# A change to a kernel

A Trainium2 kernel in raw Bass. Each change is traced through the code before it is run; then its result is given, and at the end why.

## The inputs

From the reference program:

~~~python
kernel_name = 'mk_gnn_preln_d4_gnn_r32_7aa908'
~~~

The reference program's inputs, by name, type and shape:

~~~text
x: float32 [1024, 128]
src: int32 [16384]
dst: int32 [16384]
edge_weight: float32 [16384]
L0_gnn_Wm1: float32 [256, 256]
L0_gnn_bm1: float32 [256]
L0_gnn_Wm2: float32 [256, 256]
L0_gnn_bm2: float32 [256]
L0_gnn_Wn1: float32 [512, 512]
L0_gnn_bn1: float32 [512]
L0_gnn_Wn2: float32 [512, 128]
L0_gnn_bn2: float32 [128]
L1_gnn_W0: float32 [128, 128]
L1_gnn_a_src0: float32 [4, 32]
L1_gnn_a_dst0: float32 [4, 32]
L1_gnn_b0: float32 [128]
L1_gnn_W1: float32 [128, 128]
L1_gnn_a_src1: float32 [4, 32]
L1_gnn_a_dst1: float32 [4, 32]
L1_gnn_b1: float32 [128]
L1_gnn_W2: float32 [128, 128]
L1_gnn_a_src2: float32 [4, 32]
L1_gnn_a_dst2: float32 [4, 32]
L1_gnn_b2: float32 [128]
L1_gnn_ln0_g: float32 [128]
L1_gnn_ln0_b: float32 [128]
L1_gnn_ln1_g: float32 [128]
L1_gnn_ln1_b: float32 [128]
L2_gnn_W: float32 [128, 128]
L2_gnn_b: float32 [128]
L3_gnn_W1: float32 [128, 128]
L3_gnn_b1: float32 [128]
L3_gnn_W2: float32 [128, 128]
L3_gnn_b2: float32 [128]
~~~

## The kernel

This version passes the check below. Parts that the changes do not touch are left out, as marked.

~~~python
from contextlib import ExitStack
import concourse.bass as bass
from concourse import mybir
from concourse.alu_op_type import AluOpType as ALU
P = 128
N, E, D = 1024, 16384, 128
NB = N // P
T = E // P
F2 = 2 * D
PAIR = 2 * P
NPAIR = E // PAIR + NB
NCH = 2 * NPAIR
NASK = NPAIR + 4
HEADS, C = 4, 32
CAP = 10
LN_EPS = 1e-5
SLOPE = 0.2
FRAC = 1.0 / 1024.0
FAR = -1e30
BANK = 512
fp32, bf16, fp16 = mybir.dt.float32, mybir.dt.bfloat16, mybir.dt.float16
i32, u32, i16 = mybir.dt.int32, mybir.dt.uint32, mybir.dt.int16
ACT = mybir.ActivationFunctionType
AX = mybir.AxisListType
class Chain:
    def __init__(self, eng, sem):
        self.eng, self.sem, self.count, self.base = eng, sem, 0, 0
    def __call__(self, ins):
        ins.then_inc(self.sem, 1)
        self.count += 1
        self.eng.wait_ge(self.sem, self.base + self.count)
def gnn_kernel(nc, I, out):
    ctx = ExitStack()
    with ctx:
        sems = {}
        def S(name):
            if name not in sems:
                sems[name] = ctx.enter_context(nc.semaphore(name))
            return sems[name]
        def sb(name, shape, dt=fp32):
            return ctx.enter_context(nc.sbuf_tensor(name, shape, dt))
        PS = ctx.enter_context(nc.psum_tensor("PS", [P, 8 * BANK], fp32))
        def bank(k, n=1):
            return PS[:, k * BANK:(k + n) * BANK]
        pid = sb("pid", [P, 1])
        iota = sb("iota", [P, NCH])
        early = sb("early", [P, 2, 2 * F2])
        iotaN = early[:, 0, :].bitcast(fp16)
        ident = sb("ident", [P, P])
        before = sb("before", [P, P])
        beforeb = sb("beforeb", [P, P], bf16)
# ... lines 52 to 55 left out
        CT = sb("CT", [P, NB, N])
# ... lines 57 to 81 left out
        BT = sb("BT", [P, NB, N])
        bflat = BT[:].rearrange("p b n -> p (b n)")
        PQ = bflat[:, NB * N // 2:NB * N].rearrange("p (b t f) -> p b t f", b=NB, t=2)
        Esim = bflat[:, 0:NB * N // 2].rearrange("p (b n) -> p b n", b=NB)
        H = cflat[:, 0:N].rearrange("p (b t) -> p b t", b=NB)
# ... lines 87 to 94 left out
        RING = 4
# ... lines 96 to 98 left out
        KV = cflat[:, 3 * N:3 * N + RING * 2 * NCH].rearrange("p (r k c) -> p r k c", r=RING, k=2)
# ... lines 100 to 121 left out
        G = sb("G", [P, 2, 2, 2, F2])
        edge = sb("edge", [P, 2, 2 * F2])
        MS = edge[:, 0, :].rearrange("p (k f) -> p k f", k=2)
# ... lines 125 to 132 left out
        DROW = N + P
        OHd = sb("OHd", [P, 2 * 2 * DROW], bf16)
        onehot = lambda slot, k: OHs[:, bass.ds(slot * PAIR + k * P, P)]
        part_of = lambda slot, k, j: OHe[:, bass.ds(slot * 3 * PAIR + (3 * k + j) * P, P)]
        counted = lambda slot, k: OHc[:, bass.ds(slot * PAIR + k * P, P)]
        towards = lambda slot, k: OHd[:, bass.ds(slot * 2 * DROW + k * DROW, N)]
        rank = sb("rank", [P, 2])
        keepv = sb("keepv", [P, 2])
# ... lines 141 to 144 left out
        cntf = sb("cntf", [P, N])
        zeros = hn[:, 0:NB // 2, :].rearrange("p b f -> p (b f)").bitcast(bf16)
        Ptab = nc.dram_tensor("Ptab", [N, F2], fp32, kind="Internal").ap()
        Qtab = nc.dram_tensor("Qtab", [N, F2], fp32, kind="Internal").ap()
        SKT = sb("SKT", [P, NB, N], bf16)
        SKT32 = SKT[:].rearrange("p b n -> p (b n)").bitcast(fp32)
        Wn1 = SKT32[:, 0:2 * N].rearrange("p (k n) -> p k n", k=4)
        Wn2 = hn[:, NB // 2:NB, :]
        bn1 = sb("bn1", [P, 4])
        bn2 = sb("bn2", [P, D])
        gflat = G[:].rearrange("p s t k f -> p (s t k f)")
        catT = [gflat[:, 0:N], gflat[:, N:2 * N], hnT[:]]
        n1T = [SKT32[:, 2 * N:3 * N], SKT32[:, 3 * N:4 * N], Crow[:, 2, :], Crow[:, 3, :]]
        SK = sb("SK", [P, NB, N], bf16)
        Wg = early[:, 1, :].rearrange("p (k n) -> p k n", k=4)
        WgT = sb("WgT", [P, 4, D])
        acol = sb("acol", [P, 3, 2])
        headm = sb("headm", [P, HEADS])
        Acols = sb("Acols", [P, 3, 2 * HEADS])
        EXT = D + 2 * HEADS
        Wx = sb("Wx", [P, 3, EXT])
        bg = sb("bg", [P, 3, D])
        lng = sb("lng", [P, 2])
        lnb = sb("lnb", [P, 2])
        identb = sb("identb", [P, P], bf16)
        HX = sb("HX", [P, NB, HEADS, C + 1])
        AL = sb("AL", [P, NB, 2 * HEADS])
        Sx = sb("Sx", [P, NB, HEADS])
        Aall = sb("Aall", [P, NB, HEADS])
        nmr = sb("nmr", [P, NB])
        s2n = sb("s2n", [P, NB, HEADS])
        s8 = sb("s8", [P, NB, HEADS])
        s2 = sb("s2", [P, NB, HEADS])
        rden = sb("rden", [P, NB])
        mask = SKT
        far = sb("far", [P, 1])
        RINGS = 3
        TT = [early[:].rearrange("p i f -> p (i f)"), late[:].rearrange("p i f -> p (i f)"),
              Ur[:].rearrange("p b f -> p (b f)")[:, 0:N]]
        Eb = [cntf[:], hnT[:], Wm[:].rearrange("p w k f -> p (w k f)")]
        EC = [G[:, i, :, :, :].rearrange("p t k f -> p (t k f)") for i in range(2)]\
            + [edge[:].rearrange("p i f -> p (i f)")]
        junk = [hots[:], scratch[:].rearrange("p i f -> p (i f)").bitcast(bf16)]
        UNITS = HEADS * NB
        Srow = lambda hd: 0 if hd == 0 else 6
        Arow = lambda hd: 2 + 2 * (hd % 2)
        on_dve = lambda n: n >= UNITS - NB and n % 2 == 1
        POOLED = sum(not on_dve(n) for n in range(UNITS))
        pooled = lambda n: sum(not on_dve(m) for m in range(n))
        held = lambda n: n - pooled(n)
        OT = OHd[:].bitcast(fp32)[0:C + 1, 0:N]
        Y = hn
        b2 = sb("b2", [P, D])
        W3 = sb("W3", [P, 2, D])
        b31 = sb("b31", [P, 1])
        b32 = sb("b32", [P, D])
        HP = msum[:].rearrange("p i n -> p (i n)").bitcast(bf16)[:, 0:3 * NB * D].rearrange("p (k b f) -> p k b f", k=3, f=D)
        cnt = sb("cnt", [P, NB])
        none = sb("none", [P, NB])
        alone = sqj[:].bitcast(bf16).rearrange("p (i n) -> p i n", i=2)
        zT = TT[0]
        block = ctx.enter_context(nc.Block())
        @block.sync
        def _(eng):
            eng.dma_start(x[:], I["x"].rearrange("(b p) f -> p b f", p=P)).then_inc(S("x_loaded"), 16)
            eng.dma_start(srci[:], I["src"].rearrange("(p t) -> p t", t=T)).then_inc(S("edges_loaded"), 16)
            eng.dma_start(dsti[:], I["dst"].rearrange("(p t) -> p t", t=T)).then_inc(S("edges_loaded"), 16)
            eng.dma_start(ew, I["edge_weight"].rearrange("(p t) -> p t", t=T)).then_inc(S("edges_loaded"), 16)
            eng.dma_start(Wm1[:], I["L0_gnn_Wm1"].rearrange("(k p) n -> p k n", p=P)).then_inc(S("wm_loaded"), 16)
            eng.dma_start(Wm2[:], I["L0_gnn_Wm2"].rearrange("(k p) n -> p k n", p=P)).then_inc(S("wm_loaded"), 16)
            eng.dma_start(bm1[:], I["L0_gnn_bm1"].partition_broadcast(P)).then_inc(S("wm_loaded"), 16)
            eng.dma_start(bm2[:], I["L0_gnn_bm2"].rearrange("(a n) -> a n", a=1)).then_inc(S("wm_loaded"), 16)
            for l in range(3):
                eng.dma_start(Wg[:, l, :], I[f"L1_gnn_W{l}"]).then_inc(S("wg_loaded"), 16)
                for i, a in enumerate(("src", "dst")):
                    eng.dma_start(acol[:, l, i:i + 1], I[f"L1_gnn_a_{a}{l}"].rearrange("h (c o) -> (h c) o", o=1))\
                       .then_inc(S("wg_loaded"), 16)
                eng.dma_start(bg[:, l, :], I[f"L1_gnn_b{l}"].partition_broadcast(P)).then_inc(S("wg_loaded"), 16)
            for l in range(2):
                eng.dma_start(lng[:, l:l + 1], I[f"L1_gnn_ln{l}_g"].rearrange("(p o) -> p o", o=1))\
                   .then_inc(S("wg_loaded"), 16)
                eng.dma_start(lnb[:, l:l + 1], I[f"L1_gnn_ln{l}_b"].rearrange("(p o) -> p o", o=1))\
                   .then_inc(S("wg_loaded"), 16)
            eng.dma_start(Wg[:, 3, :], I["L2_gnn_W"]).then_inc(S("wg_loaded"), 16)
            eng.wait_ge(S("PQ_ready"), NB)
            eng.dma_start(Ptab.rearrange("(b p) f -> p b f", p=P), PQ[:, :, 0, :]).then_inc(S("tables_stored"), 16)
            eng.dma_start(Qtab.rearrange("(b p) f -> p b f", p=P), PQ[:, :, 1, :]).then_inc(S("tables_stored"), 16)
            eng.wait_ge(S("tables_stored"), 32)
            eng.dma_start(Wn1, I["L0_gnn_Wn1"].rearrange("(k p) n -> p k n", p=P)).then_inc(S("wn_loaded"), 16)
            eng.wait_ge(S("hn_Tp"), 1)
            eng.dma_start(Wn2, I["L0_gnn_Wn2"].rearrange("(k p) n -> p k n", p=P)).then_inc(S("wn_loaded"), 16)
            for k in range(4):
                eng.dma_start(bn1[:, k:k + 1], I["L0_gnn_bn1"][k * P:(k + 1) * P].rearrange("(p o) -> p o", o=1))\
                   .then_inc(S("wn_loaded"), 16)
            eng.dma_start(bn2[:], I["L0_gnn_bn2"].partition_broadcast(P)).then_inc(S("wn_loaded"), 16)
            eng.dma_start(b2[:], I["L2_gnn_b"].partition_broadcast(P)).then_inc(S("w3_loaded"), 16)
            eng.dma_start(W3[:, 0, :], I["L3_gnn_W1"]).then_inc(S("w3_loaded"), 16)
            eng.dma_start(W3[:, 1, :], I["L3_gnn_W2"]).then_inc(S("w3_loaded"), 16)
            eng.dma_start(b31[:], I["L3_gnn_b1"].rearrange("(p o) -> p o", o=1)).then_inc(S("w3_loaded"), 16)
            eng.dma_start(b32[:], I["L3_gnn_b2"].partition_broadcast(P)).then_inc(S("w3_loaded"), 16)
            for i in range(2):
                eng.wait_ge(S("x_final"), i + 1)
                half = slice(i * NB // 2, (i + 1) * NB // 2)
                eng.dma_start(out.rearrange("(b p) f -> p b f", p=P)[:, half, :], x[:, half, :]).then_inc(S("stored"), 16)
            eng.wait_ge(S("stored"), 32)
# ... lines 250 to 264 left out
            def rows(s, t, k):
                g.indirect_dma_start(
                    out=G[:, s, t, k, :], out_offset=None, in_=(Ptab, Qtab)[t],
                    in_offset=bass.IndirectOffsetOnAxis(ap=stg[:, s, 2 * t + k:2 * t + k + 1], axis=0),
                ).then_inc(S(f"slot{s}_landed"), 16)
            def gather(i, s):
                eng.wait_ge(S("stg_ready"), 2 * i + s + 1)
                eng.wait_ge(S("msg_ready"), 2 * i - 1 + s)
                g.sem_inc(S("pairs_asked"), 1)
                rows(s, 0, 0)
                rows(s, 0, 1)
                rows(s, 1, 0)
                eng.wait_ge(S(f"slot{1 - s}_landed"), 64 * i + 64 * s)
                g.sem_inc(S("gathered"), 1)
                rows(s, 1, 1)
# ... lines 280 to 320 left out
        def _(eng):
            a = nc.scalar
            def layernorm(k):
                eng.wait_ge(S(f"{k}_var"), 1)
                a.activation(sd[:], ve[:], ACT.Sqrt).then_inc(S(f"{k}_sd"), 1)
# ... lines 326 to 331 left out
            eng.wait_ge(S("ln0_Tp"), 1)
            a.activation(hT[:], bank(0, 2), ACT.Copy).then_inc(S("ln0_hT"), 1)
            for b in range(NB):
                eng.wait_ge(S("PQ_done"), b + 1)
                a.activation(PQ[:, b, :, :].rearrange("p t f -> p (t f)"), bank(2 + b % 2), ACT.Copy)\
                    .then_inc(S("PQ_ready"), 1)
            eng.wait_ge(S("norms_inverted"), 1)
            for b in range(NB):
                a.activation(hn[:, b, :], h[:, b, 0:D], ACT.Copy, scale=nrm[:, b:b + 1]).then_inc(S("hn_ready"), 1)
            eng.wait_ge(S("hn_Tp"), 1)
            a.activation(hnT[:], bank(0, 2), ACT.Copy).then_inc(S("hnT_ready"), 1)
            for b in range(NB):
                eng.wait_ge(S("sim_done"), b + 1)
                a.activation(Esim[:, b, :], bank(2 + b % 2), ACT.Exp).then_inc(S("esim_ready"), 1)
            for b in range(NB):
                eng.wait_ge(S("u_done"), b + 1)
                a.activation(Ur[:, b, :], bank(b % 2)[:, 0:D + 1], ACT.Copy).then_inc(S("u_ready"), 1)
            eng.wait_ge(S("WgT_done"), 1)
            a.activation(WgT[:].rearrange("p l f -> p (l f)"), bank(4), ACT.Copy).then_inc(S("WgT_ready"), 1)
            a.activation(Wx[:, :, 0:D], Wg[:, 0:3, :], ACT.Copy).then_inc(S("Wx_ready"), 1)
            eng.wait_ge(S("Wa_done"), 1)
            a.activation(Wx[:, :, D:EXT], bank(4)[:, 0:3 * 2 * HEADS].rearrange("p (l c) -> p l c", l=3), ACT.Copy)\
                .then_inc(S("Wx_ready"), 1)
            eng.wait_ge(S("rden_ready"), 1)
            for b in range(NB):
                a.activation(Ur[:, b, 0:D], Ur[:, b, 0:D], ACT.Copy, scale=rden[:, b:b + 1]).then_inc(S("att_ready"), 1)
            eng.wait_ge(S("catT_done"), 1)
            a.activation(catT[2], bank(0, 2), ACT.Copy).then_inc(S("catT_ready"), 1)
            eng.wait_ge(S("wn_loaded"), 16 * 7)
            for i in range(6):
                m, half = divmod(i, 2)
                eng.wait_ge(S("part_done"), i + 1)
                a.activation(n1T[m][:, half * BANK:(half + 1) * BANK], bank((2, 3, 4, 6)[i % 4]), ACT.Identity,
                             bias=bn1[:, m:m + 1]).then_inc(S("part_ready"), 1)
            eng.wait_ge(S("tabs"), 1)
            eng.wait_ge(S("weights_split"), 1)
            eng.wait_ge(S("t_done"), 1)
            def scaled_onehots(g, slot):
                a.sem_inc(S("act_step"), 1)
                for k in range(2):
                    for j in range(3):
                        last = a.activation(part_of(slot, k, j), onehot(slot, k), ACT.Copy,
                                            scale=sew[:, j, bass.ds(2 * g + k, 1)])
                last.then_inc(S("scaled_ready"), 1)
            def first_layer():
                a.activation(m1T[:].rearrange("p k e -> p (k e)"), bank(6), ACT.Relu).then_inc(S("m1_ready"), 1)
            def second_layer(slot):
                a.sem_inc(S("act_step"), 1)
                a.activation(m2s[:, bass.ds(slot * 2 * F2, 2 * F2)], bank(7), ACT.Relu).then_inc(S("m2_ready"), 1)
            def widened(slot):
                a.sem_inc(S("act_step"), 1)
                a.activation(OHs32, OHs[:, bass.ds(slot * PAIR, PAIR)], ACT.Copy).then_inc(S("wide_ready"), 1)
            first_layer()
            widened(0)
            for k in range(2):
                for j in range(3):
                    last = a.activation(part_of(0, k, j), onehot(0, k), ACT.Copy, scale=sew[:, j, k:k + 1])
            last.then_inc(S("scaled_ready"), 1)
            eng.wait_ge(S("m2_done"), 1)
# ... lines 391 to 393 left out
            with eng.Fori(0, NB) as b:
# ... lines 395 to 408 left out
                eng.wait_ge(S("pair_done"), end + 1)
                a.activation(BT[:, bass.ds(b, 1), :].rearrange("p o n -> p (o n)"), bank(2, 2), ACT.Copy)\
                    .then_inc(S("weights_out"), 1)
                eng.wait_ge(S("pair_done"), end + 1)
                a.activation(msumN[:, bass.ds(b, 1), :].rearrange("p o f -> p (o f)"), bank(4)[:, 0:F2], ACT.Copy)\
                    .then_inc(S("msum_out"), 1)
            eng.wait_ge(S("gathers_over"), 1)
            for half in range(2):
                for c in range(2):
                    eng.wait_ge(S("msumT_done"), 2 * half + c + 1)
                    a.activation(catT[c][:, half * BANK:(half + 1) * BANK], bank(2 * half + c), ACT.Copy)\
                        .then_inc(S("msumT_out"), 1)
            eng.wait_ge(S("kept_out"), NB)
            for i in range(8):
                m, half = divmod(i, 2)
                to = n1T[m][:, half * BANK:(half + 1) * BANK]
                if m < 3:
                    eng.wait_ge(S("n1_summed"), i + 1)
                    a.activation(to, to, ACT.Relu).then_inc(S("n1_ready"), 1)
                else:
                    eng.wait_ge(S("n1_done"), i + 1)
                    a.activation(to, bank(6 + i % 2), ACT.Relu, bias=bn1[:, m:m + 1]).then_inc(S("n1_ready"), 1)
                if i:
                    eng.wait_ge(S("kept_counts"), i)
                a.activation(hots[:], SK[:, i, :], ACT.Copy, scale=1.0 / FRAC, accum_out=cnt[:, i:i + 1])\
                    .then_inc(S("kept_counts"), 1)
            def masked(i):
                eng.wait_ge(S("maskT_done"), i + 1)
                a.activation(mask[:, i, :], bank(2 + i).bitcast(bf16), ACT.Relu, bias=far[:], scale=FAR)\
                    .then_inc(S("mask_act"), 1)
            def to_gat(k, gain, shift):
                eng.wait_ge(S(f"{k}_scaled"), 1)
                for b in range(NB // 2, NB):
                    a.activation(h[:, b, 0:D], (x if k == "ln1" else Y)[:, b, :], ACT.Identity, bias=nmr[:, b:b + 1],
                                 scale=rstd[:, b:b + 1]).then_inc(S("normed_act"), 1)
                for half in range(2):
                    eng.wait_ge(S(f"{k}_Tp"), half + 1)
                    a.activation(hT[:, half * BANK:(half + 1) * BANK], bank(half), ACT.Relu, bias=shift, scale=gain)\
                        .then_inc(S(f"{k}_hT"), 1)
            for i in range(4):
                masked(i)
            layernorm("ln1")
            masked(4)
            to_gat("ln1", 1.0, 0.0)
            for l in range(3):
                def distances(hd):
                    eng.wait_ge(S("gat_rowD_done"), HEADS * l + hd + 1)
                    a.activation(Crow[:, hd, :], bank(2 if hd == 0 else 4, 2), ACT.Copy, scale=SLOPE - 1.0)\
                        .then_inc(S("gat_rowC"), 1)
                distances(0)
                for i, nb in enumerate((3, 3, 2)):
                    eng.wait_ge(S("gat_ext_done"), 2 * l + 1 + i // 2)
                    ext = bank((4, 5, 2)[i])[:, 0:nb * EXT].rearrange("p (b c) -> p b c", c=EXT)
                    a.activation(AL[:, 3 * i:3 * i + nb, :], ext[:, :, D:EXT], ACT.Copy)
                    a.activation(HX[:, 3 * i:3 * i + nb, :, 0:C], ext[:, :, 0:D].rearrange("p b (h c) -> p b h c", c=C),
                                 ACT.Copy).then_inc(S("gat_ext"), 1)
                distances(1)
                def sums_out(hd):
                    if hd:
                        eng.wait_ge(S("sumsT"), (HEADS - 1) * l + hd)
                    eng.wait_ge(S("gat_pv_half"), HEADS * l + hd + 1)
                    a.activation(OT[:, 0:BANK], bank(0)[0:C + 1, :], ACT.Copy).then_inc(S("sums"), 1)
                    eng.wait_ge(S("gat_pv"), UNITS * l + NB * (hd + 1))
                    a.activation(OT[:, BANK:N], bank(1)[0:C + 1, :], ACT.Copy).then_inc(S("sums"), 1)
                for n in range(UNITS):
                    hd, j = divmod(n, NB)
                    eng.wait_ge(S("gat_tt"), UNITS * l + n + 1)
                    if on_dve(n):
                        if held(n):
                            eng.wait_ge(S("gat_ec_dve"), (UNITS - POOLED) * l + held(n))
                        a.activation(bank(6, 2), TT[n % RINGS], ACT.Exp, bias=s2[:, j, hd:hd + 1])\
                            .then_inc(S("gat_exp_dve"), 1)
                    else:
                        if pooled(n) >= RINGS:
                            eng.wait_ge(S("gat_ec"), POOLED * l + pooled(n) - RINGS + 1)
                        a.activation(Eb[pooled(n) % RINGS], TT[n % RINGS], ACT.Relu, bias=s2n[:, j, hd:hd + 1], scale=-1.0)\
                            .then_inc(S("gat_bounded"), 1)
                        eng.wait_ge(S("gat_bounded"), POOLED * l + pooled(n) + 1)
                        a.activation(Eb[pooled(n) % RINGS], Eb[pooled(n) % RINGS], ACT.Exp, bias=1.0, scale=-1.0)\
                            .then_inc(S("gat_exp"), 1)
                    if hd and j == 1:
                        sums_out(hd - 1)
                    if n in (0, 3):
                        distances(2 if n == 0 else 3)
                sums_out(HEADS - 1)
                if l < 2:
                    layernorm(f"ln{l + 2}")
                    to_gat(f"ln{l + 2}", lng[:, l:l + 1], lnb[:, l:l + 1])
            def kept_transposed(b):
                eng.wait_ge(S("SKT_done"), b + 1)
                a.activation(SKT[:, :, b * P:(b + 1) * P],
                             bank((2, 3, 6, 7)[b % 4]).bitcast(bf16).rearrange("p (j n) -> p j n", j=NB), ACT.Copy,
                             scale=1.0 / FRAC).then_inc(S("SKT_ready"), 1)
            def rectified(k):
                eng.wait_ge(S(f"{k}_scaled"), 1)
                for b in range(NB):
                    a.activation(h[:, b, 0:D], x[:, b, :], ACT.Relu, bias=nmr[:, b:b + 1], scale=rstd[:, b:b + 1])\
                        .then_inc(S(f"{k}_h"), 1)
            eng.wait_ge(S("gat_smax"), 3 * UNITS)
            for b in range(4):
                kept_transposed(b)
            layernorm("ln4")
            for b in range(4, NB):
                kept_transposed(b)
            rectified("ln4")
            eng.wait_ge(S("mean_done"), 1)
            a.activation(hT[:, 0:BANK], bank(4), ACT.Copy).then_inc(S("agg_hT_act"), 1)
            layernorm("ln5")
            rectified("ln5")
            eng.wait_ge(S("w3_loaded"), 80)
            for half in range(2):
                eng.wait_ge(S("wsum_done"), half + 1)
                a.activation(hT[:, half * BANK:(half + 1) * BANK], bank(4 + half), ACT.Copy).then_inc(S("wsum_ready"), 1)
                eng.wait_ge(S("z_done"), half + 1)
                a.activation(zT[:, half * BANK:(half + 1) * BANK], bank(6 + half), ACT.Relu, bias=b31[:])\
                    .then_inc(S("z_ready"), 1)
        @block.vector
        def _(eng):
            v = nc.vector
            link = Chain(eng, S("vector_chain"))
            def link_all(send):
                for b in range(NB):
                    last = send(b)
                link(last)
# ... lines 533 to 546 left out
            def norms(k):
                link_all(lambda b: v.bn_aggr(bmv[:, b, :], bst[:, b, :]))
                v.tensor_scalar(ve[:], bmv[:, :, 1], LN_EPS, None, ALU.add).then_inc(S(f"{k}_var"), 1)
                eng.wait_ge(S(f"{k}_sd"), 1)
                link(v.reciprocal(rstd[:], sd[:]))
                link(v.tensor_tensor(rt[:], rstd[:], rstd[:], ALU.mult))
                link(v.tensor_tensor(rt[:], rt[:], ve[:], ALU.mult))
                link(v.tensor_scalar(rt[:], rt[:], -0.5, 1.5, ALU.mult, ALU.add))
                link(v.tensor_tensor(rstd[:], rstd[:], rt[:], ALU.mult))
                v.scalar_tensor_tensor(nmr[:], bmv[:, :, 0], -1.0, rstd[:], ALU.mult, ALU.mult)\
                    .then_inc(S(f"{k}_scaled"), 1)
            def to_gat(k, src):
                norms(k)
                for b in range(NB // 2):
                    v.tensor_scalar(h[:, b, 0:D], src[:, b, :], bmv[:, b, 0:1], rstd[:, b:b + 1],
                                    ALU.subtract, ALU.mult).then_inc(S("normed_dve"), 1)
            def indices(pair, slot):
                v.tensor_scalar(stg[:, bass.ds(slot, 1), :].rearrange("p o k -> p (o k)"),
                                gidx[:, bass.ds(pair, 1), :].rearrange("p o k -> p (o k)"), 1.0, None, ALU.mult)\
                    .then_inc(S("stg_ready"), 1)
# ... lines 567 to 585 left out
            eng.wait_ge(S("iotas"), 3)
            v.tensor_scalar(ident[:], iota[:, 0:P], pid[:], None, ALU.is_equal)
            link(v.tensor_scalar(before[:], iota[:, 0:P], pid[:], None, ALU.is_gt))
            v.tensor_copy(beforeb[:], before[:])
            v.tensor_scalar(notbefb[:], iota[:, 0:P], pid[:], None, ALU.is_le)
            v.tensor_copy(identb[:], ident[:]).then_inc(S("consts"), 1)
            link(v.memset(headm[:], 0.0))
            for hd in range(HEADS):
                v.memset(headm[hd * C:(hd + 1) * C, hd:hd + 1], 1.0)
            v.memset(gidx[:, NPAIR:NASK, :], 0)
            link(v.memset(HX[:, :, :, C:C + 1], 1.0))
            eng.wait_ge(S("wm_loaded"), 64)
            link(v.tensor_copy(bm2p[0:1, :], bm2[:]))
# ... lines 599 to 713 left out
            def message(g):
                slot = g & 1
                eng.wait_ge(S("gathered"), g + 2)
                indices(g + 2, slot)
                eng.wait_ge(S("t_done"), g)
                v.tensor_tensor(MS[:].rearrange("p k f -> p (k f)"),
                                G[:, bass.ds(slot, 1), 0, :, :].rearrange("p o k f -> p (o k f)"),
                                G[:, bass.ds(slot, 1), 1, :, :].rearrange("p o k f -> p (o k f)"),
                                ALU.add).then_inc(S("msg_ready"), 1)
            local = lambda pair, k: srcl[:, bass.ds(2 * pair + k, 1)]
            def read_ranks(pair):
                for k in range(2):
                    last = v.scalar_tensor_tensor(prod[:, k, :], iotaN[:, 0:P], local(pair, k), bank(5)[:, k * P:(k + 1) * P],
                                                  ALU.is_equal, ALU.mult, accum_out=rank[:, k:k + 1])
                last.then_inc(S("ranks_read"), 1)
            def keep_few():
                v.tensor_scalar(keepv[:], rank[:], float(CAP), 1.0 / FRAC, ALU.is_lt, ALU.add).then_inc(S("keep_ready"), 1)
            def count_onehots(pair, slot):
                for k in range(2):
                    last = v.tensor_scalar(counted(slot, k), iotaN[:, 0:P], local(pair, k), keepv[:, k:k + 1],
                                           ALU.is_equal, ALU.mult)
                last.then_inc(S("counts_ready"), 1)
# ... lines 736 to 791 left out
            for i in range(NB):
                link(v.tensor_tensor(CT[:, i, :], CT[:, i, :], SK[:, i, :], ALU.subtract))
                link(v.tensor_tensor(CT[:, i, i * P:(i + 1) * P], CT[:, i, i * P:(i + 1) * P], ident[:], ALU.add))
                if i < 6:
                    m, half = divmod(i, 2)
                    to = n1T[m][:, half * BANK:(half + 1) * BANK]
                    eng.wait_ge(S("n1_done"), i + 1)
                    v.tensor_tensor(to, to, bank(6 + i % 2), ALU.add).then_inc(S("n1_summed"), 1)
            v.tensor_copy(rank[:], sew[:, 0, 0:2]).then_inc(S("loops_added"), 1)
            every = lambda ap: ap.unsqueeze(1).to_broadcast([P, NB, D])
            nodes = lambda k: bank(k, 2).rearrange("p (b f) -> p b f", f=D)
            for i in range(2):
                half = slice(i * NB // 2, (i + 1) * NB // 2)
                few = bn2[:].unsqueeze(1).to_broadcast([P, NB // 2, D])
                eng.wait_ge(S("n2_done"), i + 1)
# ... lines 807 to 818 left out
            for l in range(3):
                def maxima(hd, blocks):
                    eng.wait_ge(S("gat_rowS_done"), HEADS * l + hd + 1)
                    for i in blocks:
                        n = NB * hd + i
                        if n >= 2:
                            eng.wait_ge(S("gat_smax"), UNITS * l + n - 1)
                        v.tensor_tensor_reduce(junk[n % 2], bank(Srow(hd), 2), mask[:, i, :], 1.0, 2 * FAR,
                                               ALU.subtract, ALU.max, Sx[:, i, hd:hd + 1]).then_inc(S("gat_smax"), 1)
                def columns(hd):
                    eng.wait_ge(S("gat_smax"), UNITS * l + NB * (hd + 1))
                    dcol = AL[:, :, HEADS + hd]
                    d8, below = (bank(Srow(hd))[:, i * NB:(i + 1) * NB] for i in range(2))
                    link(v.tensor_scalar(d8, dcol, 1.0 - SLOPE, None, ALU.mult))
                    link(v.scalar_tensor_tensor(below, Sx[:, :, hd], -SLOPE, d8, ALU.mult, ALU.add))
                    v.scalar_tensor_tensor(Aall[:, :, hd], Sx[:, :, hd], -1.0, below, ALU.mult, ALU.min)                        .then_inc(S("cols_ready"), 1)
                def divide(hd, half):
                    o = bank(Arow(hd) + (half.start * 2 // NB))[:, 0:NB * (C + 1)].rearrange("p (b c) -> p b c", c=C + 1)[:, half, :]
                    link(v.reciprocal(rden[:, half], o[:, :, C]))
                    return v.tensor_tensor(Y[:, half, hd * C:(hd + 1) * C], o[:, :, 0:C],
                                           rden[:, half].unsqueeze(2).to_broadcast([P, half.stop - half.start, C]),
                                           ALU.mult)
# ... lines 841 to 847 left out
                for n in range(UNITS):
# ... lines 849 to 869 left out
                    if hd and j == 4:
                        eng.wait_ge(S("sumsT"), (HEADS - 1) * l + hd)
                        divide(hd - 1, slice(0, NB)).then_inc(S("head_divided"), 1)
                eng.wait_ge(S("gat_exp_dve"), (UNITS - POOLED) * (l + 1))
                eng.wait_ge(S("gat_pv"), UNITS * l + UNITS - RINGS)
                v.scalar_tensor_tensor(EC[(UNITS - 1) % RINGS], bank(6, 2), 2.0, CT[:, NB - 1, :],
                                       ALU.min, ALU.mult).then_inc(S("gat_ec_dve"), 1)
                for i in range(2):
                    half = slice(i * NB // 2, (i + 1) * NB // 2)
                    eng.wait_ge(S("last_sumsT"), 2 * l + i + 1)
                    link(divide(HEADS - 1, half))
# ... lines 881 to 901 left out
            eng.wait_ge(S("mean_done"), 2)
            v.tensor_copy(hT[:, BANK:N], bank(5)).then_inc(S("agg_hT_dve"), 1)
            for i in range(2):
                blocks = range(i * NB // 2, (i + 1) * NB // 2)
# ... lines 906 to 916 left out
            for i in range(2):
                half = slice(i * NB // 2, (i + 1) * NB // 2)
                eng.wait_ge(S("y3_done"), i + 1)
                v.tensor_tensor(x[:, half, :], x[:, half, :], nodes(2)[:, half, :], ALU.add).then_inc(S("x_final"), 1)
        @block.tensor
        def _(eng):
            t = nc.tensor
            def transpose_nodes(src, banks):
                for b in range(NB):
                    last = t.transpose(PS[:, banks * BANK + b * P:banks * BANK + (b + 1) * P], src[:, b, 0:D], ident[:])
                return last
            eng.wait_ge(S("consts"), 1)
# ... lines 929 to 935 left out
            for b in range(NB):
                if b >= 2:
                    eng.wait_ge(S("PQ_ready"), b - 1)
                to = bank(2 + b % 2)
                t.matmul(to[:, 0:F2], hT[:, b * P:(b + 1) * P], Wm1[:, 0, :], start=True, stop=True)
                t.matmul(to[:, F2:2 * F2], hT[:, b * P:(b + 1) * P], Wm1[:, 1, :], start=True, stop=False)
                t.matmul(to[:, F2:2 * F2], first[:], bm1[:], start=False, stop=True).then_inc(S("PQ_done"), 1)
            def similar(b):
                other = N // 2 * (1 - b // (NB // 2))
                if b >= 2:
                    eng.wait_ge(S("esim_ready"), b - 1)
                t.matmul(bank(2 + b % 2), hnT[:, b * P:(b + 1) * P], hnT[:, other:other + N // 2],
                         start=True, stop=True).then_inc(S("sim_done"), 1)
            def matched(b):
                if b >= 2:
                    eng.wait_ge(S("u_ready"), b - 1)
                others = range(NB // 2, NB) if b < NB // 2 else range(NB // 2)
                for i, m in enumerate(others):
                    col = b % (NB // 2) * P
                    last = t.matmul(bank(b % 2)[:, 0:D + 1], Esim[:, m, col:col + P], h[:, m, :],
                                    start=(i == 0), stop=(i == NB // 2 - 1))
                last.then_inc(S("u_done"), 1)
            for i in range(T):
# ... lines 959 to 973 left out
                if i == 96:
                    eng.wait_ge(S("wg_loaded"), 16 * 17)
                    for l in range(4):
                        last = t.transpose(bank(4)[:, l * D:(l + 1) * D], Wg[:, l, :], ident[:])
                    last.then_inc(S("WgT_done"), 1)
                if i == 114:
                    eng.wait_ge(S("att_ready"), NB)
                    for half in range(2):
                        t.matmul(bank(half), ident[:], hT[:, half * BANK:(half + 1) * BANK], start=True, stop=True)
                    for b in range(NB):
                        last = t.matmul(PS[:, b * P:(b + 1) * P], Ur[:, b, 0:D], ident[:], start=False, stop=False,
                                        skip_group_check=True)
                    last.then_inc(S("catT_done"), 1)
# ... lines 987 to 996 left out
            def part(i):
                m, half = divmod(i, 2)
                to = bank((2, 3, 4, 6)[i % 4])
                if i >= 4:
                    eng.wait_ge(S("part_ready"), i - 3)
                t.matmul(to, Wn1[:, 0, m * P:(m + 1) * P], hT[:, half * BANK:(half + 1) * BANK], start=True, stop=False)
                t.matmul(to, Wn1[:, 3, m * P:(m + 1) * P], catT[2][:, half * BANK:(half + 1) * BANK],
                         start=False, stop=True).then_inc(S("part_done"), 1)
            part(0)
            part(1)
            eng.wait_ge(S("spans_masked"), 1)
            for a in range(2):
                last = t.transpose(bank(7)[0:NPAIR, a * P:(a + 1) * P], rngm[:, a, :], ident[:])
            last.then_inc(S("spans_turned"), 1)
            for i in range(2, 6):
# ... lines 1012 to 1015 left out
            def transposes():
                for k in range(2):
                    for f in range(2):
                        last = t.transpose(bank(6)[:, (2 * f + k) * P:(2 * f + k + 1) * P],
                                           MS[:, k, f * P:(f + 1) * P], ident[:])
                last.then_inc(S("t_done"), 1)
            def second_layer(after_counts):
                for k in range(2):
                    to = bank(7)[:, k * F2:(k + 1) * F2]
                    first_of = t.matmul(to, onesb[:], bm2p[:], start=True, stop=False)
                    if after_counts and not k:
                        first_of.then_inc(S("counts_added"), 1)
                    t.matmul(to, m1T[:, k, :], Wm2[:, 0, :], start=False, stop=False)
                    last = t.matmul(to, m1T[:, 2 + k, :], Wm2[:, 1, :], start=False, stop=True)
                last.then_inc(S("m2_done"), 1)
            def ranks(slot, pairs):
                for region, tri, k in pairs:
                    last = t.matmul(bank(5)[:, region * P:(region + 1) * P], tri[:], onehot(slot, k),
                                    start=False, stop=False, skip_group_check=True)
                return last
            def ranks_of(slot):
                ranks(slot, ((0, beforeb, 0), (1, onesb, 0), (1, beforeb, 1))).then_inc(S("ranks_done"), 1)
            def ranks_anew(slot):
                t.matmul(bank(5)[:, 0:F2], zeros[:, 0:P], zeros[:, 0:F2], start=True, stop=True)
                ranks_of(slot)
# ... lines 1041 to 1044 left out
            eng.wait_ge(S("spans_col"), 1)
            t.matmul(bank(7)[0:1, 0:NPAIR], spanc[:], ident[0:NPAIR, 0:NPAIR], start=True, stop=True)\
                .then_inc(S("spans_row"), 1)
            eng.wait_ge(S("bm2_parts"), 1)
# ... lines 1049 to 1055 left out
            with eng.Fori(0, NB) as b:
# ... lines 1057 to 1061 left out
                for k in range(5):
                    t.matmul(bank(k), zeros[:, 0:P], zeros[:, 0:BANK], start=True, stop=True)
                with eng.Fori(g0, end) as g:
                    own = g & 1
# ... lines 1066 to 1074 left out
                    with eng.Fori(span >> 3, (span & 7) + 1, 2) as d:
                        for k in range(2):
                            for i in range(2):
                                at = d * P + i * P
                                dst = OHd[:, bass.ds(at + own * 2 * DROW + k * DROW, P)]
                                t.matmul(PS[:, bass.ds(at, P)], counted(own, k), dst,
                                         start=False, stop=False, skip_group_check=True)
                                for j in range(3):
                                    t.matmul(PS[:, bass.ds(at + 2 * BANK, P)], part_of(own, k, j), dst,
                                             start=False, stop=False, skip_group_check=True)
                    eng.wait_ge(S("m1_ready"), g + 2)
# ... lines 1086 to 1099 left out
            for half in range(2):
                for c in range(2):
                    for i in range(NB // 2):
                        last = t.transpose(bank(2 * half + c)[:, i * P:(i + 1) * P],
                                           msumN[:, half * NB // 2 + i, c * P:(c + 1) * P], ident[:])
                    last.then_inc(S("msumT_done"), 1)
            for i in range(8):
# ... lines 1107 to 1112 left out
                for c in chunks:
                    src = hT[:] if c == 0 else catT[c - 1]
                    last = t.matmul(bank(6 + i % 2), Wn1[:, c, m * P:(m + 1) * P], src[:, half * BANK:(half + 1) * BANK],
                                    start=(c == chunks[0]), stop=(c == chunks[-1]))
                last.then_inc(S("n1_done"), 1)
# ... lines 1118 to 1122 left out
                if b % 4 == 3:
                    last.then_inc(S("n2_done"), 1)
            def normed(k, turn):
                for half in range(2):
                    for i in range(NB // 2):
                        b = half * NB // 2 + i
                        eng.wait_ge(S("normed_act" if half else "normed_dve"), turn * NB // 2 + i + 1)
                        last = t.transpose(PS[:, b * P:(b + 1) * P], h[:, b, 0:D], ident[:])
                    last.then_inc(S(f"{k}_Tp"), 1)
            eng.wait_ge(S("loops_added"), 1)
            for i in range(NB):
                if i >= 6:
                    eng.wait_ge(S("mask_act"), i - 5)
                for j in range(NB):
                    last = t.transpose(bank(2 + i % 6).bitcast(bf16)[:, j * P:(j + 1) * P],
                                       CThigh[:, j, i * P:(i + 1) * P], identb[:])
                last.then_inc(S("maskT_done"), 1)
            normed("ln1", 0)
            eng.wait_ge(S("Wx_ready"), 2)
            for l in range(3):
                k = f"ln{l + 1}"
                if l:
                    normed(k, l)
                def row(to, col, half):
                    return t.matmul(bank(to + half), Wx[:, l, D + col:D + col + 1].to_broadcast([P, P]),
                                    hT[:, half * BANK:(half + 1) * BANK], start=True, stop=True)
                def sources(hd):
                    row(Srow(hd), hd, 0)
                    row(Srow(hd), hd, 1).then_inc(S("gat_rowS_done"), 1)
                def distances(hd):
                    if hd >= 2:
                        eng.wait_ge(S("gat_rowC"), HEADS * l + hd)
                    row(2 if hd == 0 else 4, HEADS + hd, 0)
                    row(2 if hd == 0 else 4, HEADS + hd, 1).then_inc(S("gat_rowD_done"), 1)
                def rows(hd):
                    eng.wait_ge(S("cols_ready"), HEADS * l + hd + 1)
                    if hd == 0:
                        eng.wait_ge(S("gat_ext"), 3 * l + 3)
                    elif hd == 1:
                        eng.wait_ge(S("gat_rowC"), HEADS * l + HEADS)
                    else:
                        eng.wait_ge(S("head_divided"), (HEADS - 1) * l + hd - 1)
                    for b in range(NB):
                        to = Arow(hd) * BANK + b * P
                        last = t.matmul(PS[:, to:to + P], Aall[:, b, hd:hd + 1].to_broadcast([P, P]), ident[:],
                                        start=True, stop=True)
                    last.then_inc(S("gat_rowA_done"), 1)
                def sums_transposed(hd, half):
                    to = bank(Arow(hd) + (half if hd == HEADS - 1 else 0))
                    for i in range(half * NB // 2, (half + 1) * NB // 2):
                        last = t.transpose(to[:, i * (C + 1):(i + 1) * (C + 1)], OT[:, i * P:(i + 1) * P],
                                           ident[0:C + 1, 0:C + 1])
                    return last
                eng.wait_ge(S(f"{k}_hT"), 1)
                row(Srow(0), 0, 0)
                eng.wait_ge(S(f"{k}_hT"), 2)
                row(Srow(0), 0, 1).then_inc(S("gat_rowS_done"), 1)
                if l == 0:
                    eng.wait_ge(S("mask_act"), 5)
                    eng.wait_ge(S("mask_dve"), 3)
                distances(0)
                for b in range(NB):
                    if b == 6:
                        sources(1)
                        eng.wait_ge(S("gat_rowC"), HEADS * l + 1)
                    to = bank((4, 5, 2)[b // 3])[:, b % 3 * EXT:(b % 3 + 1) * EXT]
                    t.matmul(to, hT[:, b * P:(b + 1) * P], Wx[:, l, :], start=True, stop=False)
                    last = t.matmul(to[:, 0:D], first[:], bg[:, l, :], start=False, stop=True)
                    if b in (5, 7):
                        last.then_inc(S("gat_ext_done"), 1)
                eng.wait_ge(S("gat_ext"), 3 * l + 2)
                distances(1)
                rows(0)
                distances(2)
                for n in range(UNITS):
                    hd, j = divmod(n, NB)
                    if j == 0 and hd:
                        eng.wait_ge(S("sums"), 2 * (HEADS * l + hd))
                    if on_dve(n):
                        eng.wait_ge(S("gat_ec_dve"), (UNITS - POOLED) * l + held(n) + 1)
                    else:
                        eng.wait_ge(S("gat_ec"), POOLED * l + pooled(n) + 1)
                    for half in range(2):
                        last = t.matmul(bank(half)[0:C + 1, :], HX[:, j, hd, :],
                                        EC[n % RINGS][:, half * BANK:(half + 1) * BANK],
                                        start=(j == 0), stop=(j == NB - 1))
                        if j == NB - 1 and half == 0:
                            last.then_inc(S("gat_pv_half"), 1)
                    last.then_inc(S("gat_pv"), 1)
                    if j == 0 and hd:
                        eng.wait_ge(S("gat_tt"), UNITS * l + NB * hd)
                        sums_transposed(hd - 1, 0)
                        sums_transposed(hd - 1, 1).then_inc(S("sumsT"), 1)
                    if n == 0:
                        distances(3)
                    if j == 2 and hd + 1 < HEADS:
                        if hd + 2 < HEADS:
                            eng.wait_ge(S("cols_ready"), HEADS * l + hd + 2)
                            sources(hd + 2)
                        rows(hd + 1)
                eng.wait_ge(S("sums"), 2 * HEADS * l + 2 * HEADS - 1)
                eng.wait_ge(S("gat_tt"), UNITS * l + UNITS)
                sums_transposed(HEADS - 1, 0).then_inc(S("last_sumsT"), 1)
                eng.wait_ge(S("sums"), 2 * HEADS * l + 2 * HEADS)
                sums_transposed(HEADS - 1, 1).then_inc(S("last_sumsT"), 1)
            eng.wait_ge(S("alone_added"), NB)
            for b in range(NB):
                if b >= 4:
                    eng.wait_ge(S("SKT_ready"), b - 3)
                for j in range(NB):
                    last = t.transpose(bank((2, 3, 6, 7)[b % 4]).bitcast(bf16)[:, j * P:(j + 1) * P],
                                       SK[:, b, j * P:(j + 1) * P], identb[:])
                last.then_inc(S("SKT_done"), 1)
            eng.wait_ge(S("SKT_ready"), NB)
            for j in range(NB):
                for k in range(3):
                    eng.wait_ge(S("parts"), 3 * j + k + 1)
                    for half in range(2):
                        last = t.matmul(bank(4 + half), HP[:, k, j, :], SKT[:, j, half * BANK:(half + 1) * BANK],
                                        start=(j == 0 and k == 0), stop=(j == NB - 1 and k == 2))
                        if j == NB - 1 and k == 2:
                            last.then_inc(S("mean_done"), 1)
            for half in range(2):
                eng.wait_ge(S("agg_hT_dve" if half else "agg_hT_act"), 1)
                for b in range(half * NB // 2, (half + 1) * NB // 2):
                    last = t.matmul(PS[:, 2 * BANK + b * P:2 * BANK + (b + 1) * P], hT[:, b * P:(b + 1) * P],
                                    WgT[:, 3, :], start=True, stop=True)
                last.then_inc(S("y2_done"), 1)
            eng.wait_ge(S("w3_loaded"), 80)
            def perceptron(half):
                eng.wait_ge(S("wsum_ready"), half + 1)
                t.matmul(bank(6 + half), W3[:, 0, :], hT[:, half * BANK:(half + 1) * BANK], start=True, stop=True)\
                    .then_inc(S("z_done"), 1)
            def updates(half):
                eng.wait_ge(S("z_ready"), half + 1)
                for b in range(half * NB // 2, (half + 1) * NB // 2):
                    last = t.matmul(PS[:, 2 * BANK + b * P:2 * BANK + (b + 1) * P], zT[:, b * P:(b + 1) * P], W3[:, 1, :],
                                    start=True, stop=True)
                last.then_inc(S("y3_done"), 1)
            for half in range(2):
                for j in range(NB):
                    if not half:
                        eng.wait_ge(S("ln5_h"), j + 1)
                    t.matmul(bank(4 + half), h[:, j, 0:D], BT[:, j, half * BANK:(half + 1) * BANK],
                             start=(j == 0), stop=(j == NB - 1))
                    if half and j == 2:
# ... lines 1269 to 1271 left out
                for i in range(NB // 2):
                    last = t.matmul(bank(4 + half)[:, i * P:(i + 1) * P], h[:, half * NB // 2 + i, 0:D], ident[:],
                                    start=False, stop=False, skip_group_check=True)
                last.then_inc(S("wsum_done"), 1)
            perceptron(1)
            updates(1)
_INS = ["x", "src", "dst", "edge_weight", "L0_gnn_Wm1", "L0_gnn_bm1", "L0_gnn_Wm2", "L0_gnn_bm2", "L0_gnn_Wn1",
# ... lines 1279 to 1282 left out
def kernel(**inputs):
# ... lines 1284 to 1288 left out
    for name in _INS:
        a = np.ascontiguousarray(inputs[name])
        arrays[f"in_{name}"] = a
        aps[name] = nc.dram_tensor(f"in_{name}", a.shape, mybir.dt.from_np(a.dtype), kind="ExternalInput").ap()
    out = nc.dram_tensor("out_x", (N, D), fp32, kind="ExternalOutput").ap()
# ... lines 1294 to 1297 left out
~~~

## The check

Each version is built for the chip and then run in the instruction-level simulator with its race detector on. The run must end, and the outputs must be finite and agree with the reference within bounds. A version can fail by a data race, a semaphore race, a deadlock, NaN or inf, wrong values, a read of memory that it has not written, or a refusal by the build. The simulator fills memory that was never written with NaN and refuses most reads of bytes that still belong to an earlier tile. The race detector takes semaphore waits and drains, with what follows from them, as order. Queue order serves between TensorE's matmuls and transposes, except in the row-tile case below; on another engine it does not order a compute instruction's write after an earlier compute instruction's read, whatever the distance. It also counts as data races, when nothing orders them, two engines on one PSUM bank and 32-partition quadrant, reads included; two matmuls from different row tiles of one tiling mode into one bank and quadrant; and two Pool instructions in which different Q7 cores both read or both write the same 16 partitions, the cores being counted from each operand's start partition. A wait on an engine's compute instruction covers its earlier compute instructions. Most reads of SBUF or PSUM bytes last written under another tensor's name are refused, padding included.

## Change 1, to the kernel above

~~~diff
--- before.py
+++ after.py
@@ -192,7 +192,8 @@
         POOLED = sum(not on_dve(n) for n in range(UNITS))
         pooled = lambda n: sum(not on_dve(m) for m in range(n))
         held = lambda n: n - pooled(n)
-        OT = OHd[:].bitcast(fp32)[0:C + 1, 0:N]
+        sums_at = [slice(0, C + 1), slice(2 * C, 3 * C + 1)]
+        OT = [OHd[:].bitcast(fp32)[at, 0:BANK] for at in sums_at]
         Y = hn
         b2 = sb("b2", [P, D])
         W3 = sb("W3", [P, 2, D])
@@ -467,9 +468,9 @@
                     if hd:
                         eng.wait_ge(S("sumsT"), (HEADS - 1) * l + hd)
                     eng.wait_ge(S("gat_pv_half"), HEADS * l + hd + 1)
-                    a.activation(OT[:, 0:BANK], bank(0)[0:C + 1, :], ACT.Copy).then_inc(S("sums"), 1)
+                    a.activation(OT[0], bank(0)[sums_at[0], :], ACT.Copy).then_inc(S("sums"), 1)
                     eng.wait_ge(S("gat_pv"), UNITS * l + NB * (hd + 1))
-                    a.activation(OT[:, BANK:N], bank(1)[0:C + 1, :], ACT.Copy).then_inc(S("sums"), 1)
+                    a.activation(OT[1], bank(1)[sums_at[1], :], ACT.Copy).then_inc(S("sums"), 1)
                 for n in range(UNITS):
                     hd, j = divmod(n, NB)
                     eng.wait_ge(S("gat_tt"), UNITS * l + n + 1)
@@ -1170,8 +1171,9 @@
                 def sums_transposed(hd, half):
                     to = bank(Arow(hd) + (half if hd == HEADS - 1 else 0))
                     for i in range(half * NB // 2, (half + 1) * NB // 2):
-                        last = t.transpose(to[:, i * (C + 1):(i + 1) * (C + 1)], OT[:, i * P:(i + 1) * P],
-                                           ident[0:C + 1, 0:C + 1])
+                        col = i % (NB // 2) * P
+                        last = t.transpose(to[:, i * (C + 1):(i + 1) * (C + 1)], OT[half][:, col:col + P],
+                                           ident[sums_at[half], sums_at[half]])
                     return last
                 eng.wait_ge(S(f"{k}_hT"), 1)
                 row(Srow(0), 0, 0)
@@ -1203,7 +1205,7 @@
                     else:
                         eng.wait_ge(S("gat_ec"), POOLED * l + pooled(n) + 1)
                     for half in range(2):
-                        last = t.matmul(bank(half)[0:C + 1, :], HX[:, j, hd, :],
+                        last = t.matmul(bank(half)[sums_at[half], :], HX[:, j, hd, :],
                                         EC[n % RINGS][:, half * BANK:(half + 1) * BANK],
                                         start=(j == 0), stop=(j == NB - 1))
                         if j == NB - 1 and half == 0:
@@ -1211,7 +1213,8 @@
                     last.then_inc(S("gat_pv"), 1)
                     if j == 0 and hd:
                         eng.wait_ge(S("gat_tt"), UNITS * l + NB * hd)
-                        sums_transposed(hd - 1, 0)
+                        sums_transposed(hd - 1, 0).then_inc(S("sumsT_half"), 1)
+                        eng.wait_ge(S("sumsT_half"), (HEADS - 1) * l + hd)
                         sums_transposed(hd - 1, 1).then_inc(S("sumsT"), 1)
                     if n == 0:
                         distances(3)
~~~

### Trace

1. Hunks in the diff's order.
 - Hunk 1: `sums_at` holds partitions 0..32 and 64..96. `OT` goes from one [33, 1024] fp32 view of `OHd` to two [33, 512] views, both on columns 0..511.
 - Hunk 2: ScalarE copies bank 0 rows 0..32 into `OT[0]` and bank 1 rows 64..96 into `OT[1]`. Each still increments `sums`.
 - Hunk 3: `sums_transposed` reads `OT[half]` at `col = i % 4 * 128`, with `ident[sums_at[half], sums_at[half]]`.
 - Hunk 4: the weighted-sum matmul for half 1 writes bank 1 rows 64..96.
 - Hunk 5: the half 0 transposes increment a new semaphore `sumsT_half`, and TensorE waits for it before the half 1 transposes.

2. Shapes. `C` is 32, so the slices are 0:33 and 64:97, 33 rows each. `OHd` has 4·1152 = 4608 bf16 per partition, or 2304 fp32, so 0:512 fits. The matmul has lhsT `HX[:, j, hd, :]` [128, 33] and rhs [128, 512], giving [33, 512], one whole bank. For half 1, i = 4, 5, 6, 7 gives columns 0, 128, 256, 384, and the last slice ends at 512. Destination columns stay at `i * 33`, up to 264, and `divide` reads them at the same places.

3. Is an output at PSUM partition 64 legal with 33 columns? The Trainium skill's tensor engine page allows start partitions 0/32/64/96, taking the column tile from the output's start. Thirty-three columns span quadrants 64-95 and 96-127, a 64-wide tile at position 64, which ends at the array edge. A start at 32 or 96 would be different. ScalarE keeps partitions 64..96 on both sides of its copy, so no partition shift is involved. Legal.

4. Is the half 1 transpose legal and right? Its data is `OT[1]` on partitions 64..96 and its identity is `ident[64:97, 64:97]`, so both operands start at 64. `ident` is `iota[:, 0:P]` equal to `pid`, so the diagonal block from 64 is again an identity. The output is [128, 33]. For i = 4 it yields nodes 512..639, as the old column 512 did. The values are the same.

5. Do the half 0 and half 1 transposes collide? Half 0 contracts rows 0..32, a 64-row tile at 0; half 1 contracts rows 64..96, the same mode at 64. For heads 0..2 both go to `bank(Arow(hd))`, on all 128 partitions: different row tiles in one bank and quadrant, which queue order does not protect. The added `.then_inc(S("sumsT_half"), 1)` sits on the last half 0 transpose, and `wait_ge` follows. Values: l=0, hd=1 waits 1 after increment 1; l=1, hd=2 waits 5 after 3+2 = 5; l=2, hd=3 waits 9 after the ninth. Because the increment is attached to an engine instruction it fires on completion, and the wait covers the three transposes before it. The collision is closed.

6. The last head has no such wait. `to = bank(Arow(hd) + half)` with Arow(3) = 4 gives bank 4 for half 0 and bank 5 for half 1. Different banks, so no conflict. DVE's `divide(3, half 0)` reads bank 4 after `last_sumsT` 1, while half 1 writes bank 5.

7. What about a half 1 of one head followed by a half 0 of a later head in the same bank?
 - Bank 2 takes heads 0 and 2. `sums_transposed(0, 1)` raises `sumsT`; DVE waits on it, divides and raises `head_divided`; `rows(2)` on TensorE waits `head_divided >= 3l+1`, before the head 2 transposes.
 - Bank 4 takes heads 1 and 3. `rows(3)` waits `3l+2`, which follows the division of head 1.
 - Across layers, the last division feeds the normalization, which TensorE awaits through `normed_dve`, `normed_act` and `{k}_hT` before new transposes. DVE divides head 2 before that too.

 Bank 5 sees only half 1 tiles. Ordered.

8. Do full-array matmuls matter beside these row tiles? `rows`, the distance rows and the ext matmuls contract 128 rows, a different tiling mode, and share array rows with either tile. The check names different row tiles of one mode, so queue order serves here.

9. Could new quadrants of bank 1 be in use by another engine? Head 0's source row fills banks 0 and 1, and `maxima` reads all partitions. The first weighted-sum matmul waits for `gat_ec`, downstream of `cols_ready`, which follows head 0's maxima: `columns` waits for `gat_smax`. That gate concerns whole 128-partition reads, so quadrants 2 and 3 are covered as well. At j == 0 of later heads TensorE waits `sums` at 2·(4l+hd), both copies of the previous head.

10. Accumulation bits. `start=(j == 0)` clears bank 1 in quadrants 2 and 3, exactly those written for all eight j. Bank 0 uses quadrants 0 and 1. No other group opens in bank 1 before the copy: `sources` from head 1 uses banks 6 and 7 (`Srow`), and rows use 2..5. The sums are unharmed.

11. `OT` reuse. `sums_out(hd)` waits `sumsT` at 3l+hd for hd ≥ 1; that increment is on the last half 1 transpose and covers half 0. For hd = 0 of the next layer, both `last_sumsT` transposes precede the DVE divisions and the normalization ScalarE waits for. For l=0, the edge-loop users of `OHd` span all 128 partitions in the printed reads, so rows 64..96 share the order of rows 0..32. The lines writing `OHd` are left out. Every transpose input is freshly written by ScalarE under the name `OHd`.

12. Could the new wait deadlock? TensorE waits only on its own earlier transposes, whose inputs were awaited through `sums`. No other engine touches `sumsT_half`, so no foreign increment can meet the wait.

13. Weighing. No fault survives. The riskiest access is the half 1 transpose from row tile 64 into the bank just written from row tile 0; `eng.wait_ge(S("sumsT_half"), (HEADS - 1) * l + hd)` closes it. Residual doubt rests on the builder's treatment of 33-wide tiles at 64. The forecast is a pass.

Verdict before the run: it passes the check (chance of passing: 86 in 100).

### Result

The version passed the check.

## Why change 1 passed

A near version failed with a data race:

~~~text
PsumBankConflict: PSUM bank conflict (core 0): PE WRITE(PS) and the earlier PE WRITE(PS) both use PSUM bank 2, partitions 0-31, and nothing orders them: the earlier instruction is PE instruction #2900 and engine PE is only synchronized with PE instructions through #2894. PSUM collision: two Tensor Engine matmuls from different row tiles (stationary operands at SBUF partitions 0 and 64, tiling mode 64x128) write the same PSUM bank quadrant (partitions 0-127 and 0-127) without ordering. The PE array runs different row tiles of one tiling mode concurrently; on trn2 this is NRT error 1004 (PSUM_COLLISION) at 4 or more fp32 columns per matmul and silently wrong sums at 1-2 columns.
[cut]
~~~

From that version to this one:

~~~diff
--- before.py
+++ after.py
@@ -1214,5 +1214,6 @@
                     if j == 0 and hd:
                         eng.wait_ge(S("gat_tt"), UNITS * l + NB * hd)
-                        sums_transposed(hd - 1, 0)
+                        sums_transposed(hd - 1, 0).then_inc(S("sumsT_half"), 1)
+                        eng.wait_ge(S("sumsT_half"), (HEADS - 1) * l + hd)
                         sums_transposed(hd - 1, 1).then_inc(S("sumsT"), 1)
                     if n == 0:
~~~

The easiest place to break was `sums_transposed` for heads 0 to 2. Both halves write `bank(Arow(hd))`, bank 2 or 4, on all 128 partitions, but half 0 now takes its data from `OT[0]` on partitions 0..32 and half 1 from `OT[1]` on 64..96. Those are different row tiles of one mode. The check's rule is that queue order does not serve between TensorE instructions there. The Trainium skill's PSUM page gives the chip side: such writes to one bank raise the collision error or give silently wrong sums.

The near version lacked only `.then_inc(S("sumsT_half"), 1)` and the `wait_ge` after it. Its message names the pair: stationary operands at SBUF partitions 0 and 64, mode 64x128, bank 2, with PE synchronized only through #2894 while the earlier write is #2900. The conflict in bank 2 is likely head 0's.

The added increment sits on the last half 0 transpose, and the wait covers the earlier ones. Its values match the increments: 1 at l=0, hd=1, and 9 at l=2, hd=3.

The last head needs no such wait, since `half if hd == HEADS - 1 else 0` sends its halves to banks 4 and 5. Reuse of bank 2 or 4 by a later head goes through `head_divided`.

The trace in hindsight. The forecast was right. Step 5 decided it: it found the row tiles at 0 and 64 in one bank and closed the hazard with the line that the near version lacks. Its values 1, 5 and 9 recount correctly. Step 9's "downstream of `cols_ready`" rests partly on left-out lines, since the printed code does not show who increments `gat_ec`, but the order it claims is printed: TensorE runs `rows(0)`, which waits for `cols_ready`, before the first weighted-sum matmul. Step 11 names the left-out writers of `OHd`. The pass settles step 13's doubt about 33-wide tiles at 64 for the build and simulator. No run on a chip is shown.

To carry over. When a change moves one of two matmul or transpose operands to another partition group, check whether both still write one PSUM bank and quadrant; different row tiles of one tiling mode there need a completion wait or an explicit drain between them, or separate banks or quadrants.
